# A change to a kernel

A Trainium2 kernel in raw Bass. Each change is traced through the code before it is run; then its result is given, and at the end why.

## The inputs

From the reference program:

~~~python
kernel_name = 'mk_macaron_d1_jaxref_r8_8e13c1'
~~~

The reference program's inputs, by name, type and shape:

~~~text
L0_attn_u: float32 [1, 1024, 256]
L0_attn_in_proj_w: float32 [1288, 256]
L0_attn_conv_w: float32 [768, 4]
L0_attn_conv_b: float32 [768]
L0_attn_dt_bias: float32 [8]
L0_attn_A_log: float32 [8]
L0_attn_D_skip: float32 [8]
L0_attn_norm_w: float32 [512]
L0_attn_out_proj_w: float32 [256, 512]
L0_ffn_gate_W_packed: int32 [2048, 128]
L0_ffn_gate_scales: float32 [2048, 8]
L0_ffn_up_W_packed: int32 [2048, 128]
L0_ffn_up_scales: float32 [2048, 8]
L0_ffn_down_W_packed: int32 [256, 1024]
L0_ffn_down_scales: float32 [256, 64]
~~~

## The kernel

This version passes the check below. Parts that the changes do not touch are left out, as marked.

~~~python
from contextlib import ExitStack
import numpy as np
import concourse.bass as bass
from concourse import mybir
P = 128
SEQ = 1024
D = 256
TILE = 256
TT = TILE // P
NT = SEQ // TILE
MLP = 2048
UNITS = MLP // P
CH = UNITS // 2
WCOL = 256
DI = 512
NH = 8
HD = DI // NH
CT = 6
TAPS = 4
NPROJ = 2 * DI + 2 * P + NH
EPS = 1e-5
F32 = mybir.dt.float32
F16 = mybir.dt.float16
I32 = mybir.dt.int32
U32 = mybir.dt.uint32
ALU = mybir.AluOpType
ACT = mybir.ActivationFunctionType
AX = mybir.AxisListType
ACTIVATION_BITS = 10
FFN_BITS = 12
PROJ_BITS = 14
HIDDEN_BITS = -8
SMALLEST = 2.0 ** -30
CODE_BITS = 14
LOG_TERMS = 6
DECAY_FLOOR = -60000.0
START_LEAD = 2
START_UNITS = ([(0, n) for n in range(START_LEAD)]
               + [u for n in range(START_LEAD, UNITS) for u in ((0, n), (1, n - START_LEAD))]
               + [(1, n) for n in range(UNITS - START_LEAD, UNITS)])
def unit_bank(q):
    return 1 if q == UNITS - 1 else q % 3
def start_bank(q):
    return q % 3
def before_in_bank(q, bank):
    earlier = [u for u in range(q) if bank(u) == bank(q)]
    return earlier[-1] if earlier else (-2, -1, -2)[bank(q)]
DOWN_LAG = 3
LARGEST_AT = 24
RING = 4
F, M = "f", "m"
class Order:
    def __init__(self, names):
        self.names = names.split()
        assert len(set(self.names)) == len(self.names)
    def after(self, name, tile):
        return tile * len(self.names) + self.names.index(name) + 1
    def all(self, tiles):
        return tiles * len(self.names)
PE_M = Order("dt xc0 xc1 xc2 z0 cum z1 seg0a seg0b bt cb seg1a seg1b xt0 off0 xt1 diag0 "
             "state0 off1 diag1 state1 yt0 out0 yt1 out1")
ACT_M = Order("xc0 spe xc1 xc2 th0 zt0 zh0 th1 zt1 zh1 th2 ex La0 Lb0 bt La1 Lb1 xt0 xt1 sq0 "
              "yh0 sq1 yh1")
CONV = [f"cv{p}_{k}" for p in range(3) for k in range(2 * TAPS)]
DVE_M = Order(" ".join(["v", "na"] + CONV[:8] + ["e2", "er", "r", "r2"]
# ... lines 66 to 69 left out
POOL_M = Order("Rh0 Rl0 Rh1 Rl1 M0 xD0 xe0 yx0 sd0 M1 xD1 xe1 yx1 sd1 ve0 rs0 yn0 ve1 rs1 yn1")
DVE_LN = Order("stats0 stats1 aggr0 aggr1 xn0 xn1 lo")
POOL_LN = Order("ve rstd")
PE_AT = {0: "dt xc0", 1: "xc1", 2: "xc2", 3: "z0 cum", 4: "z1", 5: "seg0a seg0b bt",
         6: "cb seg1a seg1b", 7: "xt0 off0", 8: "xt1 diag0", 9: "state0 off1", 10: "diag1 state1",
         12: "yt0", 13: "out0 LN_m", 14: "yt1 LN_f", 15: "out1"}
ACT_AT = {0: "xc0", 1: "spe xc1", 2: "xc2 th0", 3: "zt0 zh0 th1", 4: "zt1 zh1 th2",
          5: "ex La0 Lb0 bt", 6: "La1 Lb1", 7: "xt0", 8: "xt1", 10: "sq0", 12: "yh0 sq1",
          14: "LN_m yh1"}
DVE_AT = {0: "v na", 1: "cv0", 2: "soft xs0", 3: "cv1", 4: "cv2 halo xs1", 5: "xs2 zg0 zg1",
          6: "cb", 7: "xd0", 8: "off0 xd1", 9: "y0 g0 st0", 10: "off1 y1 g1 st1",
          11: "stats", 12: "scale", 13: "yl0 out0", 14: "LN_m yl1", 15: "out1"}
POOL_AT = {3: "Rh0 Rl0", 4: "Rh1 Rl1", 6: "M0", 7: "xD0 xe0", 8: "yx0 sd0 M1", 9: "xD1 xe1",
           10: "yx1 sd1", 11: "ve0 rs0 yn0 rstd", 12: "ve1 rs1 yn1"}
def steps(engine, step):
    with engine.Fori(1, NT + 1) as s:
        step(s, True, True)
    step(NT + 1, False, True)
    step(NT + 2, False, False)
def macaron(nc, x, packed, scales, w_in, conv_w, conv_b, dt_bias, A_log, D_skip, norm_w, w_out,
            consts, out):
    with ExitStack() as ctx:
        def sb(name, shape, dt=F32):
            return ctx.enter_context(nc.sbuf_tensor(name, shape, dt))
        def sem(name):
            return ctx.enter_context(nc.semaphore(name))
        gate_up = [ctx.enter_context(nc.psum_tensor(f"gate_up{b}", [P, 2, TILE], F32)) for b in range(3)]
        down = ctx.enter_context(nc.psum_tensor("down", [P, TT, D], F32))
        R = [ctx.enter_context(nc.psum_tensor(f"mixed{b}", [P, 512], F32)) for b in range(4)]
# ... lines 99 to 105 left out
        WORDS = 3 * WCOL
        early = sb("early", [P, 11 * WORDS])
        def part(at, n, dt=F32):
            return early[:, at:at + n].bitcast(dt) if dt != F32 else early[:, at:at + n]
        pk = part(0, 2 * WORDS, U32).rearrange("p (c n) -> p c n", c=2)
        sc = part(2 * WORDS, 2 * WORDS).rearrange("p (c n) -> p c n", c=2)
        t0, t1 = part(4 * WORDS, WORDS, U32), part(5 * WORDS, WORDS, U32)
        codes = part(6 * WORDS, WORDS, U32)
        wfull = part(7 * WORDS, 4 * WORDS).rearrange("p (c n) -> p c n", c=2)
        whi = sb("whi", [P, CH, 3, 2, WCOL], F16)
        wlo = sb("wlo", [P, CH, 3, 2, WCOL], F16)
# ... lines 117 to 137 left out
        def of_tile(buffer, t):
            at = (t % NT) * (TT * D)
            cols = buffer[:, at:at + TT * D] if isinstance(t, int) else buffer[:, bass.ds(at, TT * D)]
            return cols.rearrange("p (t d) -> p t d", t=TT)
# ... lines 142 to 153 left out
        HALO = TAPS - 1
# ... lines 155 to 159 left out
        MORE = 2 * CT * TILE
# ... lines 161 to 171 left out
        L = part(MORE, TT * NH * P).rearrange("p (q h l) -> p q h l", q=TT, h=NH)
# ... lines 173 to 186 left out
        yve = sb("yve", [P, TT])
        yrs = sb("yrs", [P, TT])
        yn = sb("yn", [P, TT, DI])
        yT_hi = sb("yT_hi", [P, 4, P], F16)
        yT_lo = sb("yT_lo", [P, 4, P], F16)
        s_sflat, s_cst, s_small, s_win, s_wout = map(sem, "sflat_in cst_in small_in win_in wout_in".split())
        s_chunk = [sem("chunk_in0"), sem("chunk_in1")]
        s_x = [sem("x0_in"), sem("x1_in"), sem("x_rest_in")]
        s_out = sem("out_stored")
        set_dve, set_pe, set_act, set_pool = map(sem, "setup_dve setup_pe setup_act setup_pool".split())
        s_decoded, s_full, s_whi, s_wlo, s_wlo_down = map(
            sem, "codes_ready wfull_ready whi_ready wlo_gate_up_ready wlo_down_ready".split())
        s_step = sem("decode_step")
        gu_done, gelu_done, hidden_done, hi_done, lo_done, down_done, pass_read = map(
            sem, "gate_up_done gelu_done hidden_done hidden_hi_done hidden_lo_done down_done pass_read".split())
        m_pe, m_act, m_dve, m_pool = map(sem, "mamba_pe mamba_act mamba_dve mamba_pool".split())
        ln_dve = {s: sem(f"ln_dve_{s}") for s in (F, M)}
        ln_pool = {s: sem(f"ln_pool_{s}") for s in (F, M)}
        ln_pe = {s: sem(f"ln_pe_{s}") for s in (F, M)}
        ln_act = {s: sem(f"ln_act_{s}") for s in (F, M)}
        m_ffn, m_in, m_out = (pw[:, n:n + 1] for n in range(3))
        r_ffn, r_in, r_out = (pw[:, 3 + n:4 + n] for n in range(3))
        f_code = pw[:, 6:7]
        c_gate = pw[:, 7:8]
        c_up = pw[:, 8:9]
        c_down = pw[:, 9:10]
# ... lines 213 to 217 left out
        m_cube = pw[:, 15:16]
        x_t = x.rearrange("o (n t p) d -> (o n) p t d", p=P, t=TT)
        out_t = out.rearrange("o (n t p) d -> (o n) p t d", p=P, t=TT)
        down_bank = [down, R[3][:, :].rearrange("p (t d) -> p t d", t=TT)]
        def unit_number(f, n):
            return START_UNITS.index((f, n)) if isinstance(f, int) and f < 2 else f * UNITS + n
        block = ctx.enter_context(nc.Block())
        @block.sync
        def _(sync):
            def chunk(c):
                if c >= 2:
                    sync.wait_ge(s_full, c - 1)
                sync.dma_start(pk[:, c % 2, :].bitcast(I32), packed[:, c]).then_inc(s_chunk[c % 2], 16)
                for b in range(8):
                    sync.dma_start(sc[16 * b:16 * b + 16, c % 2, :],
                                   scales[b, c].rearrange("m n -> (m n)").partition_broadcast(16)).then_inc(s_chunk[c % 2], 16)
            sync.dma_start(sflat[:], scales.rearrange("b c m n -> (b c m n)").rearrange("(p f) -> p f", p=P)).then_inc(s_sflat, 16)
            sync.dma_start(of_tile(ffn_in, 0), x_t[0]).then_inc(s_x[0], 16)
            sync.dma_start(cst[:], consts).then_inc(s_cst, 16)
            chunk(0)
            sync.dma_start(of_tile(ffn_in, 1), x_t[1]).then_inc(s_x[1], 16)
            chunk(1)
            for t in range(2, NT):
                sync.dma_start(of_tile(ffn_in, t), x_t[t]).then_inc(s_x[2], 16)
            sync.dma_start(cw[:], conv_w).then_inc(s_small, 16)
            sync.dma_start(cb[:], conv_b).then_inc(s_small, 16)
            sync.dma_start(nw[:], norm_w).then_inc(s_small, 16)
            for t in range(TT):
                sync.dma_start(dtb[:, t, :], dt_bias.partition_broadcast(P)).then_inc(s_small, 16)
                sync.dma_start(negA[:, t, :], A_log.partition_broadcast(P)).then_inc(s_small, 16)
            sync.dma_start(dsk[:], D_skip.partition_broadcast(P)).then_inc(s_small, 16)
            chunk(2)
            sync.dma_start(win, w_in).then_inc(s_win, 16)
            sync.dma_start(wout, w_out).then_inc(s_wout, 16)
            for c in range(3, CH):
                chunk(c)
            with sync.Fori(0, NT) as t:
                sync.wait_ge(pass_read, NT + 1 + t)
                sync.dma_start(out_t[bass.ds(t, 1)].rearrange("o p t d -> p (o t) d"), of_tile(ffn_out, t)).then_inc(s_out, 16)
            sync.wait_ge(s_out, 16 * NT)
        @block.tensor
        def _(pe):
            def layer_norm_transpose(s, index, bank, free, use=None):
                use = use or s
                pe.wait_ge(ln_dve[s], DVE_LN.after("xn1", index))
                for semaphore, value in free:
                    pe.wait_ge(semaphore, value)
                for t in range(TT):
                    for kk in range(2):
                        mm = nc.tensor.transpose(R[bank][:, kk * TILE + t * P:kk * TILE + (t + 1) * P],
                                                 xn[use][:, t, kk::2], ident)
                mm.then_inc(ln_pe[s], 1)
            def gate_up_unit(f, n, q, base, bank):
                start = base is None
                tokens = M if start and f == 1 else F
                if n == 0:
                    pe.wait_ge(ln_dve[F], DVE_LN.after("lo", f))
                before = before_in_bank(q, bank)
                if not start:
                    pe.wait_ge(hidden_done, base + before + 1)
                elif before >= 0:
                    pe.wait_ge(hidden_done, before + 1)
                if start and f == 0 and n % 2 == 0:
                    pe.wait_ge(s_wlo, n // 2 + 1)
                    pe.wait_ge(s_wlo_down, n // 2 + 1)
                c, e = n // 2, n % 2
                for mat in range(2):
                    o = gate_up[bank(q)][:, mat, :]
                    for kk in range(2):
                        hi = whi[:, c, mat, kk, e * P:(e + 1) * P]
                        lo = wlo[:, c, mat, kk, e * P:(e + 1) * P]
                        nc.tensor.matmul(o, hi, xT_hi[tokens][:, kk, :], start=(kk == 0), stop=False)
                        nc.tensor.matmul(o, hi, xT_lo[tokens][:, kk, :], start=False, stop=False)
                        mm = nc.tensor.matmul(o, lo, xT_hi[tokens][:, kk, :], start=False, stop=(kk == 1))
                mm.then_inc(gu_done, 1)
            def down_unit(f, n):
                pe.wait_ge(lo_done, unit_number(f, n) + 1)
                start = isinstance(f, int) and f < 2
                if n == 0 and not start:
                    pe.wait_ge(pass_read, f)
                c, e, place = n // 2, n % 2, unit_number(f, n) % RING if start else n % RING
                for t in range(TT):
# ... lines 300 to 308 left out
            def three(o, lhs, rhs, start, stop):
                nc.tensor.matmul(o, lhs[0], rhs[0], start=start, stop=False)
                nc.tensor.matmul(o, lhs[0], rhs[1], start=False, stop=False)
                return nc.tensor.matmul(o, lhs[1], rhs[0], start=False, stop=stop)
            def mamba(name, s):
                t = s - 1
                def act_did(event):
                    pe.wait_ge(m_act, ACT_M.after(event, t))
                def dve_did(event):
                    pe.wait_ge(m_dve, DVE_M.after(event, t))
                def pool_did(event):
                    pe.wait_ge(m_pool, POOL_M.after(event, t))
                q = int(name.rstrip("ab")[-1]) if name.rstrip("ab")[-1] in "0123456789" else 0
                tok = slice(q * P, (q + 1) * P)
                tokens = (xT_hi[M], xT_lo[M])
                if name == "dt":
                    pe.wait_ge(ln_dve[M], DVE_LN.after("lo", t))
                    cols = slice(DI + CT * P, NPROJ)
                    for b in range(TT):
# ... lines 328 to 331 left out
                elif name.startswith("xc"):
                    if q == 0:
                        pe.wait_ge(ln_dve[F], DVE_LN.after("lo", s + 1))
                    elif q == 2:
                        act_did("xc0")
# ... lines 337 to 343 left out
                elif name == "cum":
                    dve_did("dA")
                    pe.wait_ge(pass_read, s + 1)
                    for n, mat in enumerate((incl, ones, later)):
                        mm = nc.tensor.matmul(R[3][:, n * TT * NH:(n + 1) * TT * NH], mat, sp["dA"][:], start=True, stop=True)
# ... lines 349 to 379 left out
                elif name.startswith("off"):
                    if q == 0:
                        dve_did("cb")
                        pe.wait_ge(set_pool, 1)
                    else:
                        dve_did("st0")
# ... lines 386 to 418 left out
            def largest(g):
                w = 1 if g == 0 else 2
                pe.wait_ge(set_dve, SET_DVE_MAX[g])
                nc.tensor.transpose(R[1][0:w, 0:P], mx[:, g:g + w], ident).then_inc(set_pe, 1)
                pe.wait_ge(set_dve, SET_DVE_DIAG[g])
                nc.tensor.matmul(R[1][:, 256:256 + w], ones[0:w, :], mdiag[0:w, 0:w],
                                 start=True, stop=True).then_inc(set_pe, 1)
            pe.wait_ge(s_cst, 16)
            largest(0)
            layer_norm_transpose(F, 0, 0, [])
# ... lines 429 to 439 left out
            layer_norm_transpose(M, 0, 2, [(ln_dve[F], DVE_LN.after("lo", 1))])
            def step(s, with_mamba, next_ffn):
                f = s + 1
                for n in range(UNITS):
# ... lines 444 to 460 left out
        def _(act):
            def layer_norm_hi(s, index, bank, free, use=None):
                for semaphore, value in free:
                    act.wait_ge(semaphore, value)
                act.wait_ge(ln_pe[s], index + 1)
                nc.scalar.activation(xT_hi[use or s][:].rearrange("p k t -> p (k t)"), R[bank][:, :], ACT.Copy).then_inc(ln_act[s], 1)
            def mamba(name, t):
                def pe_did(event):
                    act.wait_ge(m_pe, PE_M.after(event, t))
                def dve_did(event, tile=t):
                    act.wait_ge(m_dve, DVE_M.after(event, tile))
# ... lines 472 to 512 left out
            def weight_hi(c):
                act.wait_ge(s_full, c + 1)
                nc.scalar.activation(whi[:, c, :, :, :].rearrange("p m k n -> p m n k"),
                                     wfull[:, c % 2, :].rearrange("p (m n k) -> p m n k", m=3, k=2), ACT.Copy).then_inc(s_whi, 1)
            def gelu_unit(number, bank):
                act.wait_ge(gu_done, number + 1)
                nc.scalar.activation(gelu[bank][:], gate_up[bank][:, 0, :], ACT.Gelu_apprx_tanh, scale=c_gate).then_inc(gelu_done, 1)
            def hi_unit(number, place, bank, first):
                act.wait_ge(hidden_done, number + 1)
                if not first:
                    act.wait_ge(down_done, number + 1 - RING)
                nc.scalar.activation(hid_hi[:, place, :], hidden[bank][:], ACT.Copy).then_inc(hi_done, 1)
            layer_norm_hi(F, 0, 0, [])
            weight_hi(0)
            for q, (f, n) in enumerate(START_UNITS):
                if (f, n) == (1, 0):
                    layer_norm_hi(F, 1, 2, [], use=M)
                for c in range(1, CH):
                    if q == max(0, 4 * c - 5):
                        weight_hi(c)
                gelu_unit(q, start_bank(q))
                if q >= 1:
                    hi_unit(q - 1, (q - 1) % RING, start_bank(q - 1), q - 1 < RING)
                if q == LARGEST_AT + 2:
                    act.wait_ge(set_dve, SET_DVE_POW[1])
                    act.wait_ge(s_small, 16 * (4 + 2 * TT))
                    nc.scalar.activation(negA[:], negA[:], ACT.Exp).then_inc(set_act, 1)
# ... lines 540 to 545 left out
            layer_norm_hi(M, 0, 2, [(gu_done, 2 * UNITS)])
            def step(s, with_mamba, next_ffn):
                f = s + 1
                for n in range(UNITS):
# ... lines 550 to 563 left out
        def _(dve):
            def wait_apart(semaphore, value):
                dve.wait_ge(semaphore, value)
                if not isinstance(value, int):
                    cell = next(spare_cells)
                    nc.vector.memset(spare_dve[:, cell:cell + 1], 0.0)
            def layer_norm_stats(s, index, use=None):
                use = use or s
                for t in range(TT):
                    nc.vector.bn_stats(stats[use][:, t, :], of_tile(ln_src[s], index)[:, t, :]).then_inc(ln_dve[s], 1)
            def layer_norm_aggregate(s, index, use=None):
                use = use or s
                wait_apart(ln_dve[s], DVE_LN.after("stats1", index))
                for t in range(TT):
                    nc.vector.bn_aggr(aggr[use][:, t, :], stats[use][:, t, :]).then_inc(ln_dve[s], 1)
            def layer_norm_scale(s, index, use=None):
                use = use or s
                dve.wait_ge(ln_pool[s], POOL_LN.after("rstd", index))
                for t in range(TT):
                    nc.vector.tensor_scalar(xn[use][:, t, :], of_tile(ln_src[s], index)[:, t, :], aggr[use][:, t, 0:1],
                                            rstd[use][:, t:t + 1], ALU.subtract, ALU.mult).then_inc(ln_dve[s], 1)
            def layer_norm_lo(s, index, bank, use=None):
                use = use or s
                dve.wait_ge(ln_act[s], index + 1)
                nc.vector.tensor_tensor(xT_lo[use][:].rearrange("p k t -> p (k t)"), R[bank][:, :],
                                        xT_hi[use][:].rearrange("p k t -> p (k t)"), ALU.subtract).then_inc(ln_dve[s], 1)
            def own(name, t):
                dve.wait_ge(m_dve, DVE_M.after(name, t))
# ... lines 592 to 632 left out
            def mamba(name, t):
                def pe_did(event):
                    dve.wait_ge(m_pe, PE_M.after(event, t))
                def act_did(event):
                    dve.wait_ge(m_act, ACT_M.after(event, t))
# ... lines 638 to 684 left out
                elif name.startswith("yl"):
                    act_did(f"yh{q}")
                    ins = nc.vector.tensor_tensor(yT_lo[:].rearrange("p c l -> p (c l)"), R[q][:, :],
                                                  yT_hi[:].rearrange("p c l -> p (c l)"), ALU.subtract)
                elif name.startswith("out"):
                    pe_did(f"out{q}")
                    ins = nc.vector.scalar_tensor_tensor(of_tile(ffn_in, t)[:, q, :], R[3][:, 0:D], c_out,
                                                         of_tile(ffn_out, t)[:, q, :], ALU.mult, ALU.add)
                ins.then_inc(m_dve, 1)
            def decode(c):
                dve.wait_ge(s_chunk[c % 2], 16 * 9 * (c // 2 + 1))
                nc.vector.tensor_scalar(t0, pk[:, c % 2, :], 0xFF, 12, ALU.bitwise_and, ALU.logical_shift_left).then_inc(s_step, 1)
                dve.wait_ge(s_step, 3 * c + 1)
                nc.vector.scalar_tensor_tensor(t1, pk[:, c % 2, :], 24, t0, ALU.logical_shift_left, ALU.bitwise_or).then_inc(s_step, 1)
                dve.wait_ge(s_step, 3 * c + 2)
                nc.vector.tensor_scalar(t0, t1, 3, 0x0E000E00, ALU.logical_shift_right, ALU.bitwise_and).then_inc(s_step, 1)
                dve.wait_ge(s_step, 3 * c + 3)
                nc.vector.scalar_tensor_tensor(codes, t1, 0x80008000, t0, ALU.bitwise_and, ALU.bitwise_or).then_inc(s_decoded, 1)
            def weight_full(c):
                dve.wait_ge(s_decoded, c + 1)
                if c >= 2:
                    dve.wait_ge(s_wlo, c - 1)
                    dve.wait_ge(s_wlo_down, c - 1)
                nc.vector.scalar_tensor_tensor(
                    wfull[:, c % 2, :].rearrange("p (n k) -> p n k", k=2),
                    codes.bitcast(F16).rearrange("p (n k) -> p n k", k=2), f_code,
                    sc[:, c % 2, :].rearrange("p (n o) -> p n o", o=1).to_broadcast([P, 3 * WCOL, 2]),
                    ALU.mult, ALU.mult).then_inc(s_full, 1)
            def weight_lo_down(c):
                dve.wait_ge(s_whi, c + 1)
                nc.vector.tensor_tensor(
                    wlo[:, c, 2, :, :].rearrange("p k n -> p n k"),
                    wfull[:, c % 2, :].rearrange("p (m n k) -> p m n k", m=3, k=2)[:, 2, :, :],
                    whi[:, c, 2, :, :].rearrange("p k n -> p n k"), ALU.subtract).then_inc(s_wlo_down, 1)
            def hidden_unit(number, bank, before):
                dve.wait_ge(gelu_done, number + 1)
                if before is not None:
                    dve.wait_ge(lo_done, before + 1)
                nc.vector.scalar_tensor_tensor(hidden[bank][:], gate_up[bank][:, 1, :], c_up, gelu[bank][:], ALU.mult, ALU.mult).then_inc(hidden_done, 1)
            def pass_end(f, units_done, bank=0):
                dve.wait_ge(down_done, units_done)
                flat = lambda ap: ap.rearrange("p t d -> p (t d)")
                nc.vector.scalar_tensor_tensor(flat(of_tile(ffn_out, f)), flat(down_bank[bank][:]), c_down,
                                               flat(of_tile(ffn_in, f)), ALU.mult, ALU.add).then_inc(pass_read, 1)
            done = [0]
            def chained(ins):
                done[0] += 1
                ins.then_inc(set_dve, 1)
                dve.wait_ge(set_dve, done[0])
            chained(nc.vector.memset(half[:], -0.5))
            chained(nc.vector.memset(xc[:, :, 0:HALO], 0.0))
            dve.wait_ge(s_sflat, 16)
            chained(nc.vector.tensor_reduce(mx[:, 0:1], sflat[:], AX.X, ALU.max, apply_absolute_value=True))
            assert done[0] == SET_DVE_MAX[0]
            dve.wait_ge(s_x[0], 16)
            layer_norm_stats(F, 0)
            layer_norm_aggregate(F, 0)
            def powers(g, w):
                dve.wait_ge(set_pe, 2 * g + 1)
                chained(nc.vector.tensor_reduce(mrow[0:w, 0:1], R[1][0:w, 0:P], AX.X, ALU.max))
                chained(nc.vector.tensor_scalar(mdiag[0:w, 0:w], ident[0:w, 0:w], mrow[0:w, 0:1], None, ALU.mult))
                assert done[0] == SET_DVE_DIAG[g]
                dve.wait_ge(set_pe, 2 * g + 2)
                chained(nc.vector.tensor_scalar(pw[:, g:g + w], R[1][:, 256:256 + w], SMALLEST, None, ALU.max))
                chained(nc.vector.tensor_scalar(pw[:, g:g + w].bitcast(U32), pw[:, g:g + w].bitcast(U32), 0x7F800000, None, ALU.bitwise_and))
                chained(nc.vector.reciprocal(pw[:, 3 + g:3 + g + w], pw[:, g:g + w]))
            dve.wait_ge(s_cst, 16)
            powers(0, 1)
            chained(nc.vector.tensor_scalar(f_code, r_ffn, 2.0 ** (CODE_BITS + FFN_BITS), None, ALU.mult))
            layer_norm_scale(F, 0)
            decode(0)
            weight_full(0)
            chained(nc.vector.tensor_scalar(c_gate, m_ffn, 2.0 ** -(FFN_BITS + ACTIVATION_BITS), None, ALU.mult))
            chained(nc.vector.tensor_scalar(c_up, r_ffn, 2.0 ** (HIDDEN_BITS - FFN_BITS - ACTIVATION_BITS), None, ALU.mult))
            chained(nc.vector.tensor_tensor(m_cube, m_ffn, m_ffn, ALU.mult))
            chained(nc.vector.tensor_tensor(m_cube, m_cube, m_ffn, ALU.mult))
            chained(nc.vector.tensor_scalar(c_down, m_cube, 0.5 * 2.0 ** -(FFN_BITS + HIDDEN_BITS), None, ALU.mult))
            assert done[0] == SET_DVE_POW[0], done
            layer_norm_lo(F, 0, 0)
            dve.wait_ge(s_x[1], 16)
            layer_norm_stats(F, 1, use=M)
            weight_lo_down(0)
            layer_norm_aggregate(F, 1, use=M)
            decode(1)
            weight_full(1)
            layer_norm_scale(F, 1, use=M)
            def setup_largest():
                dve.wait_ge(s_small, 16 * (4 + 2 * TT))
                dve.wait_ge(s_win, 16)
                dve.wait_ge(s_wout, 16)
                for k in range(4):
                    chained(nc.vector.tensor_scalar(wout[:, k, :], wout[:, k, :], nw[:, k:k + 1], None, ALU.mult))
                chained(nc.vector.tensor_scalar(cw[:], cw[:], 0.5, None, ALU.mult))
                chained(nc.vector.tensor_scalar(cb[:], cb[:], 0.5, None, ALU.mult))
                chained(nc.vector.tensor_copy(incl16[:], incl))
                chained(nc.vector.tensor_copy(later16[:], later))
                chained(nc.vector.tensor_reduce(mx[:, 1:2], win.rearrange("p k n -> p (k n)"), AX.X, ALU.max, apply_absolute_value=True))
                chained(nc.vector.tensor_reduce(mx[:, 2:3], wout.rearrange("p k n -> p (k n)"), AX.X, ALU.max, apply_absolute_value=True))
                chained(nc.vector.memset(pw[:, 13:15], 0.0))
                assert done[0] == SET_DVE_MAX[1], done
            def setup_powers():
                powers(1, 2)
                chained(nc.vector.tensor_scalar(pw[:, 13:15], pw[:, 4:6], 2.0 ** PROJ_BITS, None, ALU.mult))
                chained(nc.vector.tensor_scalar(c_in, m_in, 2.0 ** -(PROJ_BITS + ACTIVATION_BITS), None, ALU.mult))
                chained(nc.vector.tensor_scalar(c_in_half, m_in, 2.0 ** -(PROJ_BITS + ACTIVATION_BITS + 1), None, ALU.mult))
                chained(nc.vector.tensor_scalar(c_out, m_out, 2.0 ** -(PROJ_BITS + ACTIVATION_BITS), None, ALU.mult))
                assert done[0] == SET_DVE_POW[1], done
            def setup_lo():
                dve.wait_ge(set_act, 3)
                flat = lambda ap: ap.rearrange("p k n -> p (k n)")
                chained(nc.vector.scalar_tensor_tensor(flat(win_lo[:]), flat(win), f_in, flat(win_hi[:]), ALU.mult, ALU.subtract))
                chained(nc.vector.scalar_tensor_tensor(flat(wout_lo[:]), flat(wout), f_out, flat(wout_hi[:]), ALU.mult, ALU.subtract))
                assert done[0] == SET_DVE_END
            first_out = START_UNITS.index((0, UNITS - 1)) + DOWN_LAG
            for q, (f, n) in enumerate(START_UNITS):
                if (f, n) == (1, 0):
                    layer_norm_lo(F, 1, 2, use=M)
                for c in range(2, CH):
                    if q == max(0, 4 * c - 9):
                        decode(c)
                    if q == max(1, 4 * c - 8):
                        weight_full(c)
                for c in range(1, CH):
                    if q == max(0, 4 * c - 5):
                        weight_lo_down(c)
                before = before_in_bank(q, start_bank)
                hidden_unit(q, start_bank(q), before if before >= 0 else None)
                if q == LARGEST_AT:
                    setup_largest()
                    setup_powers()
                if q == LARGEST_AT + 4:
# ... lines 816 to 829 left out
            pass_end(1, 2 * UNITS, bank=1)
            def step(s, with_mamba, next_ffn):
                f = s + 1
                for n in range(UNITS):
# ... lines 834 to 863 left out
        def _(pool):
            def wait_apart(semaphore, value):
                pool.wait_ge(semaphore, value)
                if not isinstance(value, int):
                    cell = next(spare_cells)
                    nc.gpsimd.tensor_tensor(spare_pool[:, cell:cell + 1], half[:], half[:], ALU.add)
            def layer_norm_rstd(s, index, use=None):
                use = use or s
                wait_apart(ln_dve[s], DVE_LN.after("aggr1", index))
                g = 2.0 ** (-2 * ACTIVATION_BITS)
                nc.gpsimd.tensor_scalar(ve[use][:], aggr[use][:, :, 1], EPS, g, ALU.add, ALU.mult).then_inc(ln_pool[s], 1)
                pool.wait_ge(ln_pool[s], POOL_LN.after("ve", index))
                nc.gpsimd.tensor_tensor(rstd[use][:], ve[use][:], half[:].to_broadcast([P, TT]), ALU.pow).then_inc(ln_pool[s], 1)
            def mamba(name, t):
                def pe_did(event):
                    pool.wait_ge(m_pe, PE_M.after(event, t))
                def act_did(event):
                    pool.wait_ge(m_act, ACT_M.after(event, t))
                def dve_did(event):
                    pool.wait_ge(m_dve, DVE_M.after(event, t))
                q = int(name[-1])
                by_head = lambda ap: ap.rearrange("p (h d) -> p h d", h=NH)
# ... lines 886 to 902 left out
                elif name[:2] == "yx":
                    dve_did(f"off{q}")
                    pool.wait_ge(m_pool, POOL_M.after(f"xD{q}", t))
                    ins = nc.gpsimd.tensor_tensor(yo[:, q, :], yo[:, q, :], xD[:, q, :], ALU.add)
                elif name[:2] == "sd":
# ... lines 908 to 912 left out
                elif name[:2] == "rs":
                    pool.wait_ge(m_pool, POOL_M.after(f"ve{q}", t))
                    ins = nc.gpsimd.tensor_tensor(yrs[:, q:q + 1], yve[:, q:q + 1], half[:], ALU.pow)
                elif name[:2] == "yn":
                    wait_apart(m_pool, POOL_M.after(f"rs{q}", t))
                    ins = nc.gpsimd.tensor_scalar(yn[:, q, :], y[:, q, :], yrs[:, q:q + 1], 2.0 ** ACTIVATION_BITS, ALU.mult, ALU.mult)
                ins.then_inc(m_pool, 1)
            def lo_unit(number, place, bank):
                pool.wait_ge(hi_done, number + 1)
                nc.gpsimd.tensor_tensor(hid_lo[:, place, :], hidden[bank][:], hid_hi[:, place, :],
                                        ALU.subtract).then_inc(lo_done, 1)
            def weight_lo(c):
                pool.wait_ge(s_whi, c + 1)
                for mat in range(2):
                    ins = nc.gpsimd.tensor_tensor(
                        wlo[:, c, mat, :, :].rearrange("p k n -> p n k"),
                        wfull[:, c % 2, :].rearrange("p (m n k) -> p m n k", m=3, k=2)[:, mat, :, :],
                        whi[:, c, mat, :, :].rearrange("p k n -> p n k"), ALU.subtract)
                ins.then_inc(s_wlo, 1)
            nc.gpsimd.memset(state[:], 0.0).then_inc(set_pool, 1)
            pool.wait_ge(set_dve, 1)
            layer_norm_rstd(F, 0)
            weight_lo(0)
            layer_norm_rstd(F, 1, use=M)
            for q in range(2 * UNITS):
                for c in range(1, CH):
                    if q == max(0, 4 * c - 5):
                        weight_lo(c)
                if q >= 1:
                    lo_unit(q - 1, (q - 1) % RING, start_bank(q - 1))
                if q == LARGEST_AT + 4:
                    layer_norm_rstd(F, 2)
            layer_norm_rstd(M, 0)
            last = 2 * UNITS - 1
            lo_unit(last, last % RING, start_bank(last))
            def step(s, with_mamba, next_ffn):
                f = s + 1
                for n in range(UNITS):
# ... lines 951 to 962 left out
SET_DVE_MAX = (3, 25)
SET_DVE_DIAG = (5, 27)
SET_DVE_POW = (14, 34)
SET_DVE_END = 36
def kernel(L0_attn_u, L0_attn_in_proj_w, L0_attn_conv_w, L0_attn_conv_b, L0_attn_dt_bias, L0_attn_A_log,
# ... lines 968 to 971 left out
    def rows(a, last):
        return np.asarray(a).reshape(CH, P, 2, last).transpose(3, 0, 2, 1).reshape(last, CH, 2 * P)
    def cols(a, per):
        return np.asarray(a).reshape(D, CH, per).transpose(2, 1, 0)
    packed = np.stack([rows(L0_ffn_gate_W_packed, P), rows(L0_ffn_up_W_packed, P),
                       cols(L0_ffn_down_W_packed, P)], axis=2)
    scales = np.stack([rows(L0_ffn_gate_scales, 8), rows(L0_ffn_up_scales, 8),
                       cols(L0_ffn_down_scales, 8)], axis=2)
# ... lines 980 to 998 left out
    args = [nc.dram_tensor(k, v.shape, mybir.dt.from_np(v.dtype), kind="ExternalInput").ap() for k, v in arrays.items()]
    out = nc.dram_tensor("out", (1, SEQ, D), F32, kind="ExternalOutput").ap()
# ... lines 1001 to 1004 left out
~~~

## The check

Each version is built for the chip and then run in the instruction-level simulator with its race detector on. The run must end, and the outputs must be finite and agree with the reference within bounds. A version can fail by a data race, a semaphore race, a deadlock, NaN or inf, wrong values, a read of memory that it has not written, or a refusal by the build. The simulator fills memory that was never written with NaN and refuses most reads of bytes that still belong to an earlier tile.

## Change 1, to the kernel above

~~~diff
--- before.py
+++ after.py
@@ -34,10 +34,16 @@
 CODE_BITS = 14
 LOG_TERMS = 6
 DECAY_FLOOR = -60000.0
-START_LEAD = 2
-START_UNITS = ([(0, n) for n in range(START_LEAD)]
-               + [u for n in range(START_LEAD, UNITS) for u in ((0, n), (1, n - START_LEAD))]
-               + [(1, n) for n in range(UNITS - START_LEAD, UNITS)])
+START_UNITS = ([(f, n) for c in range(CH - 2) for f in range(2) for n in (2 * c, 2 * c + 1)]
+               + [(0, UNITS - 4), (0, UNITS - 3), (1, UNITS - 4), (0, UNITS - 2), (0, UNITS - 1),
+                  (1, UNITS - 3), (1, UNITS - 2), (1, UNITS - 1)])
+def first_unit(c):
+    return START_UNITS.index((0, 2 * c))
+def pool_matrices(c):
+    return min(c, 2)
+def lo_parts_done(c):
+    by_pool = sum(pool_matrices(b) for b in range(c + 1))
+    return by_pool, 3 * (c + 1) - by_pool
 def unit_bank(q):
     return 1 if q == UNITS - 1 else q % 3
 def start_bank(q):
@@ -190,12 +196,13 @@
         yT_hi = sb("yT_hi", [P, 4, P], F16)
         yT_lo = sb("yT_lo", [P, 4, P], F16)
         s_sflat, s_cst, s_small, s_win, s_wout = map(sem, "sflat_in cst_in small_in win_in wout_in".split())
-        s_chunk = [sem("chunk_in0"), sem("chunk_in1")]
+        s_words = [sem("words_in0"), sem("words_in1")]
+        s_scales = [sem("scales_in0"), sem("scales_in1")]
         s_x = [sem("x0_in"), sem("x1_in"), sem("x_rest_in")]
         s_out = sem("out_stored")
         set_dve, set_pe, set_act, set_pool = map(sem, "setup_dve setup_pe setup_act setup_pool".split())
-        s_decoded, s_full, s_whi, s_wlo, s_wlo_down = map(
-            sem, "codes_ready wfull_ready whi_ready wlo_gate_up_ready wlo_down_ready".split())
+        s_decoded, s_full, s_whi, s_wlo_pool, s_wlo_dve = map(
+            sem, "codes_ready wfull_ready whi_ready wlo_by_pool wlo_by_dve".split())
         s_step = sem("decode_step")
         gu_done, gelu_done, hidden_done, hi_done, lo_done, down_done, pass_read = map(
             sem, "gate_up_done gelu_done hidden_done hidden_hi_done hidden_lo_done down_done pass_read".split())
@@ -224,19 +231,27 @@
         block = ctx.enter_context(nc.Block())
         @block.sync
         def _(sync):
-            def chunk(c):
+            def words(c):
+                if c >= 2:
+                    sync.wait_ge(s_decoded, c - 1)
+                sync.dma_start(pk[:, c % 2, :].bitcast(I32), packed[:, c]).then_inc(s_words[c % 2], 16)
+            def chunk_scales(c):
                 if c >= 2:
                     sync.wait_ge(s_full, c - 1)
-                sync.dma_start(pk[:, c % 2, :].bitcast(I32), packed[:, c]).then_inc(s_chunk[c % 2], 16)
-                for b in range(8):
-                    sync.dma_start(sc[16 * b:16 * b + 16, c % 2, :],
-                                   scales[b, c].rearrange("m n -> (m n)").partition_broadcast(16)).then_inc(s_chunk[c % 2], 16)
+                sync.dma_start(sc[:, c % 2, :],
+                               scales[:, c].rearrange("b m (o n) -> b o (m n)", o=1).to_broadcast([8, 16, 3 * WCOL])
+                               ).then_inc(s_scales[c % 2], 16)
             sync.dma_start(sflat[:], scales.rearrange("b c m n -> (b c m n)").rearrange("(p f) -> p f", p=P)).then_inc(s_sflat, 16)
             sync.dma_start(of_tile(ffn_in, 0), x_t[0]).then_inc(s_x[0], 16)
+            words(0)
             sync.dma_start(cst[:], consts).then_inc(s_cst, 16)
-            chunk(0)
+            chunk_scales(0)
+            words(1)
+            chunk_scales(1)
             sync.dma_start(of_tile(ffn_in, 1), x_t[1]).then_inc(s_x[1], 16)
-            chunk(1)
+            words(2)
+            chunk_scales(2)
+            words(3)
             for t in range(2, NT):
                 sync.dma_start(of_tile(ffn_in, t), x_t[t]).then_inc(s_x[2], 16)
             sync.dma_start(cw[:], conv_w).then_inc(s_small, 16)
@@ -246,11 +261,12 @@
                 sync.dma_start(dtb[:, t, :], dt_bias.partition_broadcast(P)).then_inc(s_small, 16)
                 sync.dma_start(negA[:, t, :], A_log.partition_broadcast(P)).then_inc(s_small, 16)
             sync.dma_start(dsk[:], D_skip.partition_broadcast(P)).then_inc(s_small, 16)
-            chunk(2)
+            chunk_scales(3)
             sync.dma_start(win, w_in).then_inc(s_win, 16)
             sync.dma_start(wout, w_out).then_inc(s_wout, 16)
-            for c in range(3, CH):
-                chunk(c)
+            for c in range(4, CH):
+                words(c)
+                chunk_scales(c)
             with sync.Fori(0, NT) as t:
                 sync.wait_ge(pass_read, NT + 1 + t)
                 sync.dma_start(out_t[bass.ds(t, 1)].rearrange("o p t d -> p (o t) d"), of_tile(ffn_out, t)).then_inc(s_out, 16)
@@ -278,8 +294,10 @@
                 elif before >= 0:
                     pe.wait_ge(hidden_done, before + 1)
                 if start and f == 0 and n % 2 == 0:
-                    pe.wait_ge(s_wlo, n // 2 + 1)
-                    pe.wait_ge(s_wlo_down, n // 2 + 1)
+                    pool_lo, dve_lo = lo_parts_done(n // 2)
+                    if pool_lo:
+                        pe.wait_ge(s_wlo_pool, pool_lo)
+                    pe.wait_ge(s_wlo_dve, dve_lo)
                 c, e = n // 2, n % 2
                 for mat in range(2):
                     o = gate_up[bank(q)][:, mat, :]
@@ -528,7 +546,7 @@
                 if (f, n) == (1, 0):
                     layer_norm_hi(F, 1, 2, [], use=M)
                 for c in range(1, CH):
-                    if q == max(0, 4 * c - 5):
+                    if q == max(1, first_unit(c) - 6):
                         weight_hi(c)
                 gelu_unit(q, start_bank(q))
                 if q >= 1:
@@ -691,31 +709,40 @@
                     ins = nc.vector.scalar_tensor_tensor(of_tile(ffn_in, t)[:, q, :], R[3][:, 0:D], c_out,
                                                          of_tile(ffn_out, t)[:, q, :], ALU.mult, ALU.add)
                 ins.then_inc(m_dve, 1)
-            def decode(c):
-                dve.wait_ge(s_chunk[c % 2], 16 * 9 * (c // 2 + 1))
-                nc.vector.tensor_scalar(t0, pk[:, c % 2, :], 0xFF, 12, ALU.bitwise_and, ALU.logical_shift_left).then_inc(s_step, 1)
-                dve.wait_ge(s_step, 3 * c + 1)
-                nc.vector.scalar_tensor_tensor(t1, pk[:, c % 2, :], 24, t0, ALU.logical_shift_left, ALU.bitwise_or).then_inc(s_step, 1)
-                dve.wait_ge(s_step, 3 * c + 2)
-                nc.vector.tensor_scalar(t0, t1, 3, 0x0E000E00, ALU.logical_shift_right, ALU.bitwise_and).then_inc(s_step, 1)
-                dve.wait_ge(s_step, 3 * c + 3)
-                nc.vector.scalar_tensor_tensor(codes, t1, 0x80008000, t0, ALU.bitwise_and, ALU.bitwise_or).then_inc(s_decoded, 1)
+            def decode(c, steps):
+                for step in steps:
+                    if step == 0:
+                        dve.wait_ge(s_words[c % 2], 16 * (c // 2 + 1))
+                        ins = nc.vector.tensor_scalar(t0, pk[:, c % 2, :], 0xFF, 12, ALU.bitwise_and, ALU.logical_shift_left)
+                    else:
+                        dve.wait_ge(s_step, 3 * c + step)
+                        if step == 1:
+                            ins = nc.vector.scalar_tensor_tensor(t1, pk[:, c % 2, :], 24, t0, ALU.logical_shift_left, ALU.bitwise_or)
+                        elif step == 2:
+                            ins = nc.vector.tensor_scalar(t0, t1, 3, 0x0E000E00, ALU.logical_shift_right, ALU.bitwise_and)
+                        else:
+                            ins = nc.vector.scalar_tensor_tensor(codes, t1, 0x80008000, t0, ALU.bitwise_and, ALU.bitwise_or)
+                    ins.then_inc(s_decoded if step == 3 else s_step, 1)
             def weight_full(c):
                 dve.wait_ge(s_decoded, c + 1)
+                dve.wait_ge(s_scales[c % 2], 16 * (c // 2 + 1))
                 if c >= 2:
-                    dve.wait_ge(s_wlo, c - 1)
-                    dve.wait_ge(s_wlo_down, c - 1)
+                    pool_lo, dve_lo = lo_parts_done(c - 2)
+                    if pool_lo:
+                        dve.wait_ge(s_wlo_pool, pool_lo)
+                    dve.wait_ge(s_wlo_dve, dve_lo)
                 nc.vector.scalar_tensor_tensor(
                     wfull[:, c % 2, :].rearrange("p (n k) -> p n k", k=2),
                     codes.bitcast(F16).rearrange("p (n k) -> p n k", k=2), f_code,
                     sc[:, c % 2, :].rearrange("p (n o) -> p n o", o=1).to_broadcast([P, 3 * WCOL, 2]),
                     ALU.mult, ALU.mult).then_inc(s_full, 1)
-            def weight_lo_down(c):
+            def weight_lo_dve(c):
                 dve.wait_ge(s_whi, c + 1)
-                nc.vector.tensor_tensor(
-                    wlo[:, c, 2, :, :].rearrange("p k n -> p n k"),
-                    wfull[:, c % 2, :].rearrange("p (m n k) -> p m n k", m=3, k=2)[:, 2, :, :],
-                    whi[:, c, 2, :, :].rearrange("p k n -> p n k"), ALU.subtract).then_inc(s_wlo_down, 1)
+                for mat in range(pool_matrices(c), 3):
+                    nc.vector.tensor_tensor(
+                        wlo[:, c, mat, :, :].rearrange("p k n -> p n k"),
+                        wfull[:, c % 2, :].rearrange("p (m n k) -> p m n k", m=3, k=2)[:, mat, :, :],
+                        whi[:, c, mat, :, :].rearrange("p k n -> p n k"), ALU.subtract).then_inc(s_wlo_dve, 1)
             def hidden_unit(number, bank, before):
                 dve.wait_ge(gelu_done, number + 1)
                 if before is not None:
@@ -749,10 +776,10 @@
                 chained(nc.vector.tensor_scalar(pw[:, g:g + w].bitcast(U32), pw[:, g:g + w].bitcast(U32), 0x7F800000, None, ALU.bitwise_and))
                 chained(nc.vector.reciprocal(pw[:, 3 + g:3 + g + w], pw[:, g:g + w]))
             dve.wait_ge(s_cst, 16)
+            decode(0, range(4))
             powers(0, 1)
             chained(nc.vector.tensor_scalar(f_code, r_ffn, 2.0 ** (CODE_BITS + FFN_BITS), None, ALU.mult))
             layer_norm_scale(F, 0)
-            decode(0)
             weight_full(0)
             chained(nc.vector.tensor_scalar(c_gate, m_ffn, 2.0 ** -(FFN_BITS + ACTIVATION_BITS), None, ALU.mult))
             chained(nc.vector.tensor_scalar(c_up, r_ffn, 2.0 ** (HIDDEN_BITS - FFN_BITS - ACTIVATION_BITS), None, ALU.mult))
@@ -760,14 +787,14 @@
             chained(nc.vector.tensor_tensor(m_cube, m_cube, m_ffn, ALU.mult))
             chained(nc.vector.tensor_scalar(c_down, m_cube, 0.5 * 2.0 ** -(FFN_BITS + HIDDEN_BITS), None, ALU.mult))
             assert done[0] == SET_DVE_POW[0], done
-            layer_norm_lo(F, 0, 0)
             dve.wait_ge(s_x[1], 16)
             layer_norm_stats(F, 1, use=M)
-            weight_lo_down(0)
             layer_norm_aggregate(F, 1, use=M)
-            decode(1)
+            layer_norm_lo(F, 0, 0)
+            weight_lo_dve(0)
+            layer_norm_scale(F, 1, use=M)
+            decode(1, range(4))
             weight_full(1)
-            layer_norm_scale(F, 1, use=M)
             def setup_largest():
                 dve.wait_ge(s_small, 16 * (4 + 2 * TT))
                 dve.wait_ge(s_win, 16)
@@ -800,13 +827,15 @@
                 if (f, n) == (1, 0):
                     layer_norm_lo(F, 1, 2, use=M)
                 for c in range(2, CH):
-                    if q == max(0, 4 * c - 9):
-                        decode(c)
-                    if q == max(1, 4 * c - 8):
+                    if q == max(0, first_unit(c) - 9):
+                        decode(c, (0, 1))
+                    if q == max(0, first_unit(c) - 8):
+                        decode(c, (2, 3))
+                    if q == first_unit(c) - 7:
                         weight_full(c)
                 for c in range(1, CH):
-                    if q == max(0, 4 * c - 5):
-                        weight_lo_down(c)
+                    if q == max(1, first_unit(c) - 5):
+                        weight_lo_dve(c)
                 before = before_in_bank(q, start_bank)
                 hidden_unit(q, start_bank(q), before if before >= 0 else None)
                 if q == LARGEST_AT:
@@ -921,23 +950,22 @@
                 pool.wait_ge(hi_done, number + 1)
                 nc.gpsimd.tensor_tensor(hid_lo[:, place, :], hidden[bank][:], hid_hi[:, place, :],
                                         ALU.subtract).then_inc(lo_done, 1)
-            def weight_lo(c):
-                pool.wait_ge(s_whi, c + 1)
-                for mat in range(2):
-                    ins = nc.gpsimd.tensor_tensor(
-                        wlo[:, c, mat, :, :].rearrange("p k n -> p n k"),
-                        wfull[:, c % 2, :].rearrange("p (m n k) -> p m n k", m=3, k=2)[:, mat, :, :],
-                        whi[:, c, mat, :, :].rearrange("p k n -> p n k"), ALU.subtract)
-                ins.then_inc(s_wlo, 1)
+            def weight_lo_pool(c, mat):
+                if mat == 0:
+                    pool.wait_ge(s_whi, c + 1)
+                nc.gpsimd.tensor_tensor(
+                    wlo[:, c, mat, :, :].rearrange("p k n -> p n k"),
+                    wfull[:, c % 2, :].rearrange("p (m n k) -> p m n k", m=3, k=2)[:, mat, :, :],
+                    whi[:, c, mat, :, :].rearrange("p k n -> p n k"), ALU.subtract).then_inc(s_wlo_pool, 1)
             nc.gpsimd.memset(state[:], 0.0).then_inc(set_pool, 1)
             pool.wait_ge(set_dve, 1)
             layer_norm_rstd(F, 0)
-            weight_lo(0)
             layer_norm_rstd(F, 1, use=M)
             for q in range(2 * UNITS):
                 for c in range(1, CH):
-                    if q == max(0, 4 * c - 5):
-                        weight_lo(c)
+                    for mat in range(pool_matrices(c)):
+                        if q == max(0, first_unit(c) - 5 + mat):
+                            weight_lo_pool(c, mat)
                 if q >= 1:
                     lo_unit(q - 1, (q - 1) % RING, start_bank(q - 1))
                 if q == LARGEST_AT + 4:
~~~

### Trace

1. The hunks, in order.
   - Constants: `START_UNITS` is reordered; `first_unit`, `pool_matrices` and `lo_parts_done` are new.
   - Semaphores: `s_chunk` splits into `s_words` and `s_scales`; `s_wlo`/`s_wlo_down` become `s_wlo_pool`/`s_wlo_dve`.
   - Sync: `chunk` splits into `words` (into `pk`) and `chunk_scales` (one DMA into `sc`); the issue order changes in the next two hunks.
   - PE: `gate_up_unit` waits on the counts of `lo_parts_done`.
   - ACT: `weight_hi` is placed by `first_unit(c) - 6`.
   - DVE: `decode` takes steps; `weight_full` waits on scales and on the new counts; `weight_lo_dve` handles matrices from `pool_matrices(c)` to 2.
   - DVE setup: `decode(0, range(4))` moves ahead of `powers`; `layer_norm_lo(F, 0, 0)` moves behind `layer_norm_stats(F, 1)` and `layer_norm_aggregate(F, 1)`; `layer_norm_scale(F, 1)` moves ahead of `decode(1)`.
   - DVE loop: new places for decode, `weight_full` and `weight_lo_dve`.
   - Pool: `weight_lo(0)` goes; `weight_lo_pool(c, mat)` is placed by q.

2. The unit list. CH = 8, UNITS = 16. For c = 0..5, q = 4c..4c+3 holds (0,2c), (0,2c+1), (1,2c), (1,2c+1), which is 24 units. Then q = 24..31 holds (0,12), (0,13), (1,12), (0,14), (0,15), (1,13), (1,14), (1,15). All 32 pairs appear once. `first_unit(c)` is 4c up to c = 6 and 27 for c = 7. Unit (1,0) is q = 2.

3. Do the parts add up? `pool_matrices` gives 0, 1, 2, 2, ... so `lo_parts_done(0)` = (0, 3), (1) = (1, 5), (2) = (3, 6), (7) = (13, 11). DVE increments once per matrix: 3, then 2, then 1 each, giving 3, 5, 6, ..., 11. Pool increments 0, 1, 3, ..., 13. The counts agree, and `if pool_lo:` skips the zero wait.

4. Is a chunk load able to overwrite live words? `words(2)` waits `s_decoded` >= 1; step 1 of decode(0), the last but two, reads `pk` and its successors wait on it through `s_step`, so `pk` slot 0 is free by then. `chunk_scales(2)` waits `s_full` >= 1, and only `weight_full(0)` reads that `sc` slot. Each slot has its own pair of semaphores. For slot 0, chunk 2's DMA is issued only after chunk 0's full 16 was waited on, so the mixing of two in-flight DMAs that the Trainium skill's DMA page warns about does not arise: `s_words[c % 2]` is awaited at `16 * (c // 2 + 1)`.

5. Is the new scales DMA well formed? `scales[:, c]` is [8, 3, 256] by `rows(..., 8)` and `axis=2`; `"b m (o n) -> b o (m n)"` makes [8, 1, 768], broadcast to [8, 16, 768]. The destination has 128 rows of 768, and row 16b+j takes b, as the eight old DMAs did. Both sides name 98304 elements. A source may repeat under a zero step. Whether the builder accepts a 3-D source against a 2-D destination is not settled by this line alone; `packed[:, c]` into `pk[:, c % 2, :]` appears to pair [128, 3, 256] with [128, 768] in the same way, unless lines 980 to 998 reshape it. This is left as a small risk.

6. Moved decode(0): it waits `s_words[0]` >= 16, which `words(0)` meets with no wait of its own. It touches `t0`, `t1`, `codes` at disjoint word ranges 4, 5, 6. `weight_full(0)` still follows `f_code`, which is chained. Nothing is blocked up to that point.

7. Moved layer norm calls: which counts does `ln_dve[F]` reach? `DVE_LN` has seven names, so `after(name, tile)` is `tile * 7 + index + 1`. The argument `use=M` changes only the buffers; the semaphore is `ln_dve[s]` with s = F. By hand, in the DVE's new program order:
   - `layer_norm_stats(F, 0)`: 1, 2.
   - `layer_norm_aggregate(F, 0)` waits `after("stats1", 0)` = 2, then raises to 3, 4.
   - `layer_norm_scale(F, 0)`: 5, 6.
   - `dve.wait_ge(s_x[1], 16)` is met by the load of tile 1, issued after `chunk_scales(1)`, neither waiting on DVE.
   - `layer_norm_stats(F, 1, use=M)`: 7, 8.
   - `layer_norm_aggregate(F, 1, use=M)` runs `wait_apart(ln_dve[s], DVE_LN.after("stats1", index))` = 7 + 1 + 1 = 9.

   The count is 8. The missing increment is that of `lo` of tile 0, now in `layer_norm_lo(F, 0, 0)`, which stands behind the wait in the same stream.

8. Can another increment supply the ninth? The printed increments of `ln_dve` are all in the four DVE layer norm helpers. PE raises `ln_pe`, ACT `ln_act`, Pool `ln_pool`; each only waits on `ln_dve`. In the old order, `layer_norm_lo(F, 0, 0)` came before the stats and gave 7, the stats gave 8 and 9, and the wait passed. So the DVE stream stops at 8 < 9 on every schedule.

9. Does something fail before that stop? PE's `gate_up_unit(0, 0)` waits `after("lo", 0)` = 7, which `stats0` of tile 1 now meets before `xT_lo[F]` is written. The same unit then waits `s_wlo_dve` >= 3, and `weight_lo_dve(0)` lies beyond the DVE's stop, so the matmuls never read `xT_lo[F]`. Pool's `layer_norm_rstd(F, 1)` waits 7 + 4 = 11 and stays blocked. ACT finishes `layer_norm_hi(F, 0)` and `weight_hi(0)`, then waits `gu_done` >= 1. The early 7 is a wrong meaning without a read behind it, and the increments all come from one engine in order.

10. Remaining places, briefly. `weight_full(3)` at q = 5 would wait (1, 5), whose DVE parts are issued at q = 1 and Pool part at q = 0. Decode of chunk 2 has steps 0..3 at q = 0 and `weight_full(2)` at q = 1; for chunk 7 they are at q = 18, 19 and 20. `weight_lo_dve(7)` is at q = 22 and `weight_hi(7)` at q = 21. These raise no earlier fault. The bodies of `down_unit` and of the PE setup loop are partly left out and are not needed.

11. Weighing. The certain fault is the DVE waiting on its own later increment: 9 is needed, 8 is reached, with `layer_norm_lo(F, 0, 0)` behind the wait. It occurs on every schedule and before the early-met 7 can do damage. The only thing that could come sooner is a build refusal of the scales DMA, judged unlikely. The forecast is a hang.

Verdict before the run: it deadlocks (chance of passing: 3 in 100).

### Result

The version deadlocked.

~~~text
DeadlockException: Deadlock detected!
simulate(): machine quiescent with 76 timeline(s) still parked — deadlock:
  core 0 I-132: parked on SemWait { wait: SyncWait { sync_type: semaphore, id: 121, ant_name: Some("wlo_by_dve"), wait_mode: sem_ge_imm, wait_value: Some(3), wait_reg: None }, receive_overhead_ns: 29 }
~~~

## Trying a fix

Steps 7 and 8 found it. The message's `wlo_by_dve` wait for 3 is PE's first unit, waiting for `weight_lo_dve(0)`, which lies beyond the DVE's unmet wait of 9. Moving `layer_norm_lo(F, 0, 0)` ahead of tile 1's stats restores the increments in `DVE_LN` order.

~~~diff
--- before.py
+++ after.py
@@ -788,8 +788,8 @@
             chained(nc.vector.tensor_scalar(c_down, m_cube, 0.5 * 2.0 ** -(FFN_BITS + HIDDEN_BITS), None, ALU.mult))
             assert done[0] == SET_DVE_POW[0], done
+            layer_norm_lo(F, 0, 0)
             dve.wait_ge(s_x[1], 16)
             layer_norm_stats(F, 1, use=M)
             layer_norm_aggregate(F, 1, use=M)
-            layer_norm_lo(F, 0, 0)
             weight_lo_dve(0)
             layer_norm_scale(F, 1, use=M)
~~~

`lo` of tile 0 raises `ln_dve[F]` to 7, the stats give 8 and 9, and aggregation reaches 11 for Pool. `layer_norm_lo` needs only ACT's copy of tile 0, which depends on nothing later. `weight_lo_dve(0)` then supplies PE's 3. No count or space total changes. The remaining risk is a fault in the reordered unit loop, hidden until now, especially through the left-out PE setup lines; the printed waits show none. Chance of passing: 85 in 100.

The patched version passed the check.

The run confirms that the order of the increments was the fault and that no second one lay behind it in the check; the patched version was not run on a chip. The patch cures the fault and leaves the rest of the change in place. It gives up one part: `layer_norm_stats(F, 1, use=M)` again stands behind the DVE's wait for ACT's copy of tile 0, so that overlap is lost.

## Why change 1 failed

The deciding rule comes from the code: one counter assumes the program order of `DVE_LN`, in which `lo` of a tile precedes `stats0` of the next. Nothing but the order of the calls in the DVE stream keeps to it. Before the change, `layer_norm_lo(F, 0, 0)` stood ahead of tile 1's stats and protected these waits. A chip would hang too, since the Trainium skill's hang page lists unsatisfiable semaphore waits as a cause. That is not run.

The trace in hindsight. The forecast was right. Step 7 decided it, and step 9 derived the PE wait that the message prints. Step 1 places the changes of the sync issue order "in the next two hunks"; they are in the hunk that splits `chunk` and in the one after it, which changes nothing in the argument. In step 8, "each only waits on `ln_dve`" is false for ACT: its printed `layer_norm_hi` waits on `ln_pe`. The conclusion stands, since `ln_act` is the only layer norm semaphore that the printed ACT code raises. The doubt of step 5 about the scales DMA is settled: the version was built and simulated. The early 7 noted in step 9 was a second effect of the same misplaced call. The patched version lacks it, because `layer_norm_lo` there supplies the seventh increment itself. Step 8 covers printed increments only; some DVE and step lines are left out.

To carry over. When calls that share one counting semaphore are reordered within an engine, recount each wait in the new program order, and check that no wait needs an increment issued behind it or is met early by another event.
